# A change to a kernel

A Trainium2 kernel in raw Bass for eight cores. Each change is traced through the code before it is run; then its result is given, and at the end why.

## The inputs

The reference program's inputs, by name, type and shape, before any split over the cores:

~~~text
x: float32 [64, 128, 128]
adj: float32 [128, 128]
L0_gnn_Wg0: float32 [128, 128]
L0_gnn_bg0: float32 [128]
L0_gnn_Wg1: float32 [128, 128]
L0_gnn_bg1: float32 [128]
L0_gnn_Wih: float32 [4, 512, 128]
L0_gnn_Whh: float32 [4, 512, 128]
L0_gnn_bih: float32 [4, 512]
L0_gnn_bhh: float32 [4, 512]
L1_gnn_W1: float32 [128, 128]
L1_gnn_b1: float32 [128]
L1_gnn_W2: float32 [128, 128]
L1_gnn_b2: float32 [128]
L2_gnn_W: float32 [3, 128, 128]
L2_gnn_bias: float32 [128]
L3_gnn_Wqkv: float32 [128, 384]
L3_gnn_Wo: float32 [128, 128]
~~~

## The kernel

This version passes the check below. Parts that the changes do not touch are left out, as marked.

~~~python
from contextlib import ExitStack
import concourse.bass as bass
from concourse import mybir
F32 = mybir.dt.float32
ALU = mybir.AluOpType
ACT = mybir.ActivationFunctionType
AX = mybir.AxisListType
CORES = 8
N = 128
GB = 4
LANES = 2
GW = GB * N
SKIPS = 4
PTS = 8
H = N // 2
SEG = 16
BLOCK = 8
REFINE = 2
LN_EPS = 1e-5
NEG = -1e30
TINY = 1e-30
SPLIT = 1e-10
ZERO = 1e-8
LEAST = 1e-17
NONE = 1e-31
RESCALE = 4
SUMS_ON_VECTOR = N // 2
E2_MIN = 1e-14
CLUSTER = 0.25
GUARD = 1e-24
CLIP = 1e15
REC_MAX = 1e7
CUT = N // 8
EPS_LAPACK = 2.0 ** -24
NSTEP = N - 2
WIDTH = 4.0
FIRST_STEP = WIDTH / (N * PTS)
def build(nc, x, adj, Wg0, bg0, Wg1, bg1, Wih, Whh, bih, bhh, W1, b1, W2, b2, W3, b3, Wqkv, Wo, out):
    B = x.shape[0]
    assert B == LANES * GB
    T = B * N
    with ExitStack() as ctx:
        sbuf = lambda name, shape: ctx.enter_context(nc.sbuf_tensor(name, shape, F32))
        sem = lambda name: ctx.enter_context(nc.semaphore(name))
        bank = [ctx.enter_context(nc.psum_tensor(f"bank{i}", [128, 512], F32)) for i in range(8)]
        ident, ones, below, beside = (sbuf(n, [N, N]) for n in ("ident", "ones", "below", "beside"))
        iota_f, from_end = sbuf("iota_f", [N, N]), sbuf("from_end", [N, N])
        half_ident, off_diag = sbuf("half_ident", [N, N]), sbuf("off_diag", [N, N])
# ... lines 49 to 53 left out
        chosen = ctx.enter_context(nc.sbuf_tensor("chosen", [N, 8], mybir.dt.uint32))
        lap, deg_row, hs = sbuf("lap", [N, N]), sbuf("deg_row", [N, N]), sbuf("hs", [N, 8])
        BQ = sbuf("BQ", [N, 2, N])
# ... lines 57 to 66 left out
        QT = sbuf("QT", [N, N])
# ... lines 68 to 75 left out
        PAIRS = SEG // 2
# ... lines 77 to 82 left out
        QFB = sbuf("QFB", [N, 2, N])
        RFB = sbuf("RFB", [N, 2, N])
        gam, onehot, dxs = sbuf("gam", [N, N]), sbuf("onehot", [N, N]), sbuf("dxs", [N, N])
        zdn, zup, zt = sbuf("zdn", [N, N]), sbuf("zup", [N, N]), sbuf("zt", [N, N])
        AU, E, rec = sbuf("AU", [N, N]), sbuf("E", [N, N]), sbuf("rec", [N, N])
        es, sg = sbuf("es", [N, 64]), sbuf("sg", [N, 64])
        VT, U, UT = sbuf("VT", [N, N]), sbuf("U", [N, N]), sbuf("UT", [N, N])
# ... lines 90 to 97 left out
        NPG = 4 * SKIPS
# ... lines 99 to 112 left out
        G = matrices[:, 0:H // 2 * 8 * PTS].rearrange("p (j r c d f) -> p j r c d f", r=2, c=2, d=2, f=PTS)
        G2 = matrices[:, 0:4 * N].rearrange("p (j r c d) -> p j r c d", r=2, c=2, d=2)
        BLOCKS, ROWS = N // BLOCK, BLOCK + 4
# ... lines 116 to 125 left out
        e_vec, e_ten, e_pool = sem("e_vec"), sem("e_ten"), sem("e_pool")
# ... lines 127 to 134 left out
        NA = ("agg", "lin", "lin1", "mix")
# ... lines 136 to 142 left out
        lam_in, lam_out, vec_signed, vt_ready, eig_done = (sem(n) for n in
            ("lam_in", "lam_out", "vec_signed", "vt_ready", "eig_done"))
        vec_ready, rf_in, rf_AU, rf_S, rf_C, rf_UE, rf_EU, rf_chain = (sem(n) for n in
            ("vec_ready", "rf_in", "rf_AU", "rf_S", "rf_C", "rf_UE", "rf_EU", "rf_chain"))
        rf_gamma, basis_done, basis_copied, basis_squared = (sem(n) for n in
            ("rf_gamma", "basis_done", "basis_copied", "basis_squared"))
        NB = ("back", "agg", "lin", "lout", "spec", "split0", "split1", "split2", "mixs", "xT", "qk", "val", "score",
# ... lines 150 to 153 left out
        LN = [{n: sem(f"ln{i}_{n}") for n in ("in", "stat", "aggr", "ve", "rstd", "shift", "out")} for i in range(4)]
        first_out, out_stored = sem("first_out"), sem("out_stored")
        FUNC = {0: ACT.Sigmoid, 1: ACT.Sigmoid, 2: ACT.Tanh, 3: ACT.Sigmoid}
        ORDER = {3: (0, 2, 3), 4: (0, 2, 1, 3)}
        lanes = range(LANES)
        FIRST, SECOND = range(GB // 2), range(GB // 2, GB)
# ... lines 160 to 165 left out
        FILL_FROM, PIECES = 4, {"agg": GB, "lin": 2 * GB, "lin1": 2 * GB, "mix": GB}
# ... lines 167 to 171 left out
        WEIGHTS_FROM, PER_WEIGHT = at + 4, 3
        SETUPS = 3
# ... lines 174 to 181 left out
        CMP_BEFORE = 4
        def windows(p, L, s):
            v4 = hid[:, :].rearrange("p (b t) -> p b t", t=N)[:, L * GB:(L + 1) * GB, 0:N // p * p]
            return v4.rearrange("p b (w q) -> p b w q", q=p)[:, :, :, s]
# ... lines 186 to 213 left out
        def _(act):
            act.wait_ge(rows_done, 1)
            act.activation(rows_row[:, :], bank[6][0:1, 0:N], ACT.Copy).then_inc(rows_read, 1)
            def take_up(name, L):
                k, func = {"agg": (0, ACT.Copy), "lin": (1, ACT.Relu), "lin1": (0, ACT.Copy), "mix": (1, ACT.Relu)}[name]
                src = bank_conv(L, k)[:, :]
                dst = {"agg": aggA[L][:, :], "lin": linA[L], "lin1": lin1A[L], "mix": hid[:, L * GW:(L + 1) * GW]}[name]
                act.wait_ge(pA[name], L + 1)
                act.activation(dst, by_graph(src) if name.startswith("lin") else src, func).then_inc(rA[name], 1)
            def take_weight(i):
                if i < 8:
# ... lines 225 to 255 left out
            act.wait_ge(qt_done, 1)
            act.activation(QT[:, :], bank[7][:, N:2 * N], ACT.Copy).then_inc(qt_read, 1)
            act.wait_ge(levels_set, 1)
            act.activation(G[:, PAIRS:H // 2, 0, 0, :, :], spread_n(slice(PAIRS, H // 2)), ACT.Copy).then_inc(levels_spread, 1)
            def tanh(q, p, w, L):
                act.wait_ge(c_done, LANES * q + L + 1)
                act.activation(tanhc[L][:, 0:w], cell[L][:, 0:w], ACT.Tanh).then_inc(tanh_done, 1)
# ... lines 263 to 277 left out
            def first_norm(L):
                act.wait_ge(LN[0]["shift"], L + 1)
                for b in range(GB):
                    ins = act.activation(X1[L][:, b, :], bank1(L, 0)[:, b * N:(b + 1) * N], ACT.Identity,
                                         bias=shift[L][:, b:b + 1], scale=rstd[0][L][:, b:b + 1])
                ins.then_inc(LN[0]["out"], 1)
            first_norm(0)
            act.wait_ge(basis_done, 1)
            act.activation(zt[:, :], bank[1][:, 0:N], ACT.Copy).then_inc(basis_copied, 1)
            act.wait_ge(basis_copied, 1)
            act.activation(onehot[:, :], zt[:, :], ACT.Square).then_inc(basis_squared, 1)
            first_norm(1)
            def evac(src_bank, name, dst, k, L, func=ACT.Copy, **kw):
                act.wait_ge(pB[name], L + 1)
                act.activation(dst[L], by_graph(src_bank(L, k)[:, :]), func, **kw).then_inc(rB[name], 1)
            def exponentials(L):
                for b in range(GB):
                    if b in (FIRST[0], SECOND[0]):
                        act.wait_ge(sm_max, 2 * L + b // len(FIRST) + 1)
                    ins = act.activation(SC[L][:, b, :], SC[L][:, b, :], ACT.Exp, bias=smax[L][:, b:b + 1],
                                         accum_out=ssum[L][:, b:b + 1])
                ins.then_inc(sm_exp, 1)
# ... lines 300 to 325 left out
        def _(pool):
# ... lines 327 to 353 left out
            pool.wait_ge(e_pool, 3)
            pool.tensor_tensor(adj3T[:, 2 * N:3 * N], adjT[:, :], adj3T[:, 0:N], ALU.subtract).then_inc(e_pool, 1)
            pool.wait_ge(e_pool, 4)
            pool.tensor_tensor(adj3T[:, 2 * N:3 * N], adj3T[:, 2 * N:3 * N], adj3T[:, N:2 * N], ALU.subtract)\
# ... lines 358 to 363 left out
            def root(i, L):
                pool.wait_ge(LN[i]["ve"], L + 1)
                pool.tensor_tensor(rstd[i][L][:, :], ve[i][L][:, :], nhalf[:, 0:GB], ALU.pow).then_inc(LN[i]["rstd"], 1)
# ... lines 367 to 385 left out
        def _(pe):
            pe.wait_ge(const_ready, 6)
            pe.wait_ge(ld_adj, 16)
            pe.transpose(bank[0][:, 0:N], adj_sb[:, :], ident[:, :]).then_inc(e_ten, 1)
            pe.wait_ge(e_vec, 9)
            pe.matmul(bank[1][:, 0:N], ones[:, :], deg_row[:, :], start=True, stop=True).then_inc(e_ten, 1)
            pe.wait_ge(e_vec, 11)
            pe.transpose(bank[0][:, 0:N], lap[:, :], ident[:, :]).then_inc(e_ten, 1)
            pe.matmul(bank[6][0:1, 0:N], ones[:, 0:1], adjT[:, :], start=True, stop=True).then_inc(rows_done, 1)
            pe.wait_ge(e_vec, 14)
            pe.matmul(bank[7][:, 0:N], BQ[:, 0, 0:1].broadcast_to([N, N]), ident[:, :], start=True, stop=True)\
                .then_inc(e_ten, 1)
            pe.wait_ge(rows_read, 1)
            def convolutions():
# ... lines 400 to 436 left out
            def weights(i):
# ... lines 438 to 453 left out
                elif i == 9:
                    pe.wait_ge(wt_read, 6)
                    pe.matmul(bank_conv(0, 1)[:, 0:NPG], b_nat[:, 0, :], ident[0:NPG, 0:NPG], start=True, stop=False)
                    pe.matmul(bank_conv(0, 1)[:, 0:NPG], b_nat[:, 1, :], ident[0:NPG, 0:NPG], start=False, stop=True)\
                        .then_inc(setup_done, 1)
                else:
                    pe.wait_ge(wt_read, 8)
                    pe.wait_ge(setup_read, 1)
# ... lines 462 to 465 left out
            for k in range(NSTEP):
                q = k + 1
                z = 2 if k % RESCALE == RESCALE - 1 else 1
                pe.wait_ge(w_ready, k + 1)
                pe.matmul(bank_y[k % 2][:, q:N], prod[:, z:z + 1].broadcast_to([N, N]), BQ[:, 0, q:N], start=True, stop=True)\
                    .then_inc(y_done, 1)
                if k >= FILL_FROM:
                    next(conv, None)
                if k + 1 in weight_at:
                    weights(weight_at[k + 1])
# ... lines 476 to 481 left out
            for q, (p, s, nw, ng, n0) in enumerate(stages):
                w = GB * nw
                if q == CMP_BEFORE:
                    pe.wait_ge(cmp_ready, 1)
                    pe.matmul(bank[3][:, 0:N], ones[:, :], gam[:, :], start=True, stop=True).then_inc(cmp_summed, 1)
                    pe.wait_ge(cmp_ready, 2)
                    pe.matmul(bank[3][:, N:N + 1], gam[:, :], ones[:, 0:1], start=True, stop=True)
                    pe.matmul(bank[3][:, N + 1:N + 1 + PTS], onehot[:, :], cnt[:, :], start=True, stop=True)\
                        .then_inc(cmp_summed, 1)
# ... lines 491 to 505 left out
                            pe.matmul(out_k[k], WhhT[:, 4 * (p - 1) + gate, :], hprev[L][:, 0:w],
                                      start=False, stop=True).then_inc(gate_done, 1)
            pe.wait_ge(gate_read, gates_before)
            for L in lanes:
                pe.wait_ge(hid_copied, L + 1)
                for b in range(GB):
                    o = bank1(L, 0)[:, b * N:(b + 1) * N]
                    pe.matmul(o, HS[L][:, b, :], ident[:, :], start=True, stop=False)
                    mm = pe.matmul(o, ident[:, :], xs[L][:, b, :], start=False, stop=True)
                mm.then_inc(pB["back"], 1)
            def keep_clock(times, spare=1):
                for _ in range(times):
                    pe.matmul(bank[spare][:, 0:N], ident[:, :], ident[:, :], start=True, stop=True)
            pe.wait_ge(vec_ready, 1)
            pe.transpose(bank[3][:, 0:N], zt[:, :], ident[:, :]).then_inc(e_ten, 1)
            pe.wait_ge(lam_in, 1)
            pe.matmul(bank[7][:, 0:N], ones[:, :], deg_row[:, :], start=True, stop=True).then_inc(lam_out, 1)
            pe.wait_ge(vt_ready, 1)
            pe.matmul(bank[4][:, 0:N], QT[:, :], VT[:, :], start=True, stop=True).then_inc(e_ten, 1)
            pe.matmul(bank[5][:, 0:N], VT[:, :], QT[:, :], start=True, stop=True).then_inc(e_ten, 1)
            for r in range(REFINE):
                last = r == REFINE - 1
                pe.wait_ge(rf_in, 3 * r + 1)
                pe.matmul(bank[4][:, 0:N], lap[:, :], U[:, :], start=True, stop=True).then_inc(rf_AU, 1)
                pe.matmul(bank[3][:, 0:N], U[:, :], U[:, :], start=True, stop=True).then_inc(rf_S, 1)
                if last:
                    pe.matmul(bank[1][:, 0:N], U[:, :], BQ[:, 1, :], start=True, stop=True).then_inc(basis_done, 1)
                pe.wait_ge(rf_in, 3 * r + 2)
                pe.matmul(bank[5][:, 0:N], U[:, :], AU[:, :], start=True, stop=True).then_inc(rf_C, 1)
                pe.wait_ge(rf_gamma, r + 1)
                if not last:
                    pe.matmul(bank[4][:, 0:N], UT[:, :], gam[:, :], start=True, stop=False)
                pe.matmul(bank[6][:, 0:N], gam[:, :], UT[:, :], start=True, stop=False)
                pe.wait_ge(rf_in, 3 * r + 3)
                if not last:
                    pe.matmul(bank[4][:, 0:N], UT[:, :], E[:, :], start=False, stop=True).then_inc(rf_UE, 1)
                pe.matmul(bank[6][:, 0:N], E[:, :], UT[:, :], start=False, stop=True).then_inc(rf_EU, 1)
            keep_clock(4, 3)
            pe.wait_ge(vec_signed, 1)
            pe.transpose(bank[4][:, 0:N], UT[:, :], ident[:, :]).then_inc(e_ten, 1)
            pe.wait_ge(eig_done, 1)
            pe.wait_ge(e_pool, 6)
            def each(banks, name, k, L, lhsT, rhs, waits):
                for s in waits:
                    pe.wait_ge(s, L + 1)
                for b in range(GB):
                    o = banks(L, k)[:, b * N:(b + 1) * N]
                    if rhs is None:
                        mm = pe.transpose(o, lhsT[L][:, b, :], ident[:, :])
                    else:
                        mm = pe.matmul(o, lhsT[L][:, b, :], rhs(b), start=True, stop=True)
                mm.then_inc(pB[name], 1)
            def whole(banks, name, k, L, lhsT, src, waits):
                for s in waits:
                    pe.wait_ge(s, L + 1)
                pe.matmul(banks(L, k)[:, :], lhsT, flat(src[L]), start=True, stop=True).then_inc(pB[name], 1)
            adj_k = lambda k: (lambda b: adj3T[:, k * N:(k + 1) * N])
            def split(k, L):
                banks, place = ((bank2, 0), (bank2, 1), (bank1, 1))[k]
                each(banks, f"split{k}", place, L, X3, adj_k(k), [LN[1]["out"]])
            def mix_split(L):
                for k in range(3):
                    pe.wait_ge(rB[f"split{k}"], L + 1)
                for b in range(GB):
                    for k, Y in enumerate((Y0, Y1, Y2)):
                        mm = pe.matmul(bank2(L, 1)[:, b * N:(b + 1) * N], Y[L][:, b, :], W3_sb[:, k, :],
                                       start=k == 0, stop=k == 2)
                mm.then_inc(pB["mixs"], 1)
# ... lines 574 to 579 left out
            for L in lanes:
                whole(bank1, "spec", 0, L, UT[:, :], P2, [rB["lout"]])
            keep_clock(16)
            for k in range(3):
                split(k, 0)
# ... lines 585 to 589 left out
            def query_key(L):
                whole(bank2, "qk", 1, L, Wqk[:, :], XT, [rB["xT"]])
            def value(L):
                each(bank2, "val", 0, L, XT, lambda b: Wvo[:, :], [])
            def score(L):
                each(bank2, "score", 1, L, XM, lambda b: XT[L][:, b, :], [rB["qk"]])
            def attend_T(L):
                each(bank2, "attT", 0, L, SC, None, [sm_exp, rB["val"]])
            def attend(L):
                each(bank2, "att", 1, L, Y0, lambda b: VV[L][:, b, :], [rB["attT"]])
            each(bank2, "xT", 0, 0, X2, None, [LN[2]["out"]])
            query_key(0)
            value(0)
            score(0)
            each(bank2, "xT", 0, 1, X2, None, [LN[2]["out"]])
            query_key(1)
            value(1)
            attend_T(0)
            score(1)
            attend(0)
            keep_clock(8)
            attend_T(1)
            keep_clock(3)
            attend(1)
        @block.vector
        def _(v):
            n = [0]
            def step(ins):
                n[0] += 1
                ins.then_inc(e_vec, 1)
                v.wait_ge(e_vec, n[0])
# ... lines 621 to 623 left out
            step(v.scalar_tensor_tensor(lap[:, :], adj_sb[:, :], 1.0, ident[:, :], ALU.mult, ALU.mult,
                                        accum_out=hs[:, 2:3]))
            v.wait_ge(e_ten, 1)
            step(v.tensor_reduce(hs[:, 1:2], bank[0][:, 0:N], AX.X, ALU.add))
            step(v.scalar_tensor_tensor(hs[:, 5:6], hs[:, 0:1], hs[:, 1:2], hs[:, 2:3], ALU.add, ALU.subtract))
            step(v.tensor_scalar(hs[:, 3:4], hs[:, 5:6], TINY, None, ALU.max))
            step(v.tensor_copy(adjT[:, :], bank[0][:, 0:N]))
            step(v.scalar_tensor_tensor(lap[:, :], ident[:, :], hs[:, 5:6], adj_sb[:, :], ALU.mult, ALU.subtract))
            v.wait_ge(e_pool, 1)
            step(v.scalar_tensor_tensor(hs[:, 6:7], hs[:, 5:6], 0.0, hs[:, 4:5], ALU.is_gt, ALU.mult))
            step(v.tensor_scalar(deg_row[:, :], ident[:, :], hs[:, 6:7], None, ALU.mult))
            step(v.tensor_scalar(lap[:, :], lap[:, :], hs[:, 6:7], None, ALU.mult))
            v.wait_ge(e_ten, 2)
            step(v.tensor_tensor(lap[:, :], lap[:, :], bank[1][:, 0:N], ALU.mult))
            Bm, Q = BQ[:, 0, :], BQ[:, 1, :]
            step(v.tensor_copy(Q, ident[:, :]))
            v.wait_ge(e_ten, 3)
            step(v.tensor_tensor(lap[:, :], lap[:, :], bank[0][:, 0:N], ALU.add))
            step(v.scalar_tensor_tensor(Bm, lap[:, :], 0.5, beside[:, :], ALU.mult, ALU.add))
            step(v.tensor_scalar(lap[:, :], lap[:, :], 0.5, None, ALU.mult))
            v.memset(E_rep[:, N - 1:N], 0.0)
            for P in (polys, poly1):
# ... lines 646 to 650 left out
            v.memset(inv_gam[:, 0:1], 1.0)
            v.wait_ge(e_ten, 4)
            v.tensor_copy(xrow[0][:, :], bank[7][:, 0:N]).then_inc(x_ready, 1)
            own_count = 0
            def own(ins):
                nonlocal own_count
                own_count += 1
                ins.then_inc(hh_own, 1)
                return own_count
            def update_Q(x_q, k):
                v.wait_ge(upd_ready, k + 1)
                return own(v.scalar_tensor_tensor(Q[:, k + 1:N], x_q, upd[:, 1:2], Q[:, k + 1:N], ALU.mult, ALU.add))
            def update_B(x_q, k):
                v.scalar_tensor_tensor(Bm[:, k + 1:N], x_q, upd[:, 0:1], Bm[:, k + 1:N], ALU.mult, ALU.add)\
                    .then_inc(B_updated, 1)
            for k in range(NSTEP):
# ... lines 667 to 700 left out
                at_bv = own(v.scalar_tensor_tensor(minus_bv, norm2[:, :], half_turned, sumsq[:, :], ALU.mult, ALU.subtract))
                v.wait_ge(hh_own, at_signs)
                ins = v.scalar_tensor_tensor(beta, flipped, -0.5, norm2[:, :], ALU.add, ALU.mult)
                beta_made = (beta_set, k // RESCALE + 1) if rescale else (hh_own, own_count + 1)
# ... lines 705 to 755 left out
            v.tensor_scalar(level_n[:, 0, 1:N], NE2[:, 0:N - 1], E2_MIN, -1.0, ALU.max, ALU.mult)
            v.tensor_scalar(level_n[:, 1, :], NE2[:, ::-1], E2_MIN, -1.0, ALU.max, ALU.mult).then_inc(levels_set, 1)
            v.memset(es[:, 2:3], FIRST_STEP)
            step(v.tensor_scalar(es[:, 3:4], iota_p[:, :], WIDTH / N, es[:, 0:1], ALU.mult, ALU.add))
# ... lines 760 to 793 left out
                def __init__(self, sem):
                    self.sem, self.c = sem, 0
                def __call__(self, ins):
                    self.c += 1
                    ins.then_inc(self.sem, 1)
                    v.wait_ge(self.sem, self.c)
                def mark(self, ins):
                    self.c += 1
                    ins.then_inc(self.sem, 1)
                    return self.c
                def need(self, mark):
                    v.wait_ge(self.sem, mark)
                def end(self):
                    v.sem_clear(range(self.sem.num, self.sem.num + 1))
            def sweep(lstm_slots):
# ... lines 809 to 828 left out
                SEGS = H // SEG
                def neighbours(s_, half):
                    levels = slice(SEG // 2 * half, SEG // 2 * (half + 1))
                    lower, upper = (polys[:, s_, 1 + i + levels.start:1 + i + levels.stop, :] for i in range(2))
                    return v.tensor_tensor(cmpb[:, :, :].rearrange("p (s t d) f -> p s t (d f)", t=SEG, d=2)[:, s_, levels, :],
                                           lower, upper, ALU.mult)
                for i in range(5):
                    build(0, i)
                for s_ in range(SEGS):
                    P = polys[:, s_, :, :]
# ... lines 839 to 903 left out
            link.end()
            v.tensor_scalar(gam[:, :], iota_f[:, :], cnt[:, 0:1], None, ALU.is_ge).then_inc(cmp_ready, 1)
            next(lstm)
            next(lstm)
# ... lines 908 to 919 left out
            EARLY, LATE = (4, 5, 6, 7), (11, 12, 13, 14)
# ... lines 921 to 966 left out
            SEGMENTS = N // SEG
            UPPER, LOWER = (1, SEG // 2 + 2), (SEG // 2 + 2, SEG + 2)
            def guarded(s_):
                return link.mark(v.tensor_scalar(rpoly1[:, s_, 1:SEG + 2, :], poly1[:, s_, 1:SEG + 2, :], GUARD, None, ALU.add))
            def inverted(s_, levels):
                rp = rpoly1[:, s_, levels[0]:levels[1], :]
                return link.mark(v.reciprocal(rp, rp))
            def ratios(d, forth, segs):
                out = (QFB if forth else RFB)[:, d, ::1 if d == 0 else -1].rearrange("p (s t) -> p s t", t=SEG)[:, segs, :]
                here, following = slice(1, SEG + 1), slice(2, SEG + 2)
                over, under = (following, here) if forth else (here, following)
                return link.mark(v.tensor_tensor(out, poly1[:, segs, over, d], rpoly1[:, segs, under, d], ALU.mult))
            HALF = slice(0, SEGMENTS // 2)
            for s_ in range(SEGMENTS):
                P, start, half = poly1[:, s_, :, :], poly1[:, s_, 0:2, :], poly1[:, s_, BLOCK:BLOCK + 2, :]
                def block_terms(i):
                    return link.mark(v.tensor_tensor(
                        terms8[:, :, :, :], G8[:, 2 * s_ + i, 0:BLOCK, :, :],
                        P[:, BLOCK * i:BLOCK * i + 2, :].unsqueeze(1).broadcast_to([N, BLOCK, 2, 2]), ALU.mult))
                def block_state(i):
                    return link.mark(v.tensor_tensor(P[:, BLOCK * i + 2:BLOCK * i + BLOCK + 2, :], terms8[:, :, 0, :],
                                                     terms8[:, :, 1, :], ALU.add))
# ... lines 989 to 1003 left out
                link.need(at_state)
                at_mags = link.mark(v.scalar_tensor_tensor(mags[:, :, 0:2], half, -1.0, half, ALU.mult, ALU.max))
                at_terms = block_terms(1)
                link.need(at_mags)
                at_mag = link.mark(v.scalar_tensor_tensor(mags[:, 0, 0:2], mags[:, 0, 0:2], TINY, mags[:, 1, 0:2],
                                                          ALU.max, ALU.max))
                if s_ >= SEGMENTS - 2:
                    ratios(s_ % 2, False, HALF)
                link.need(at_terms)
                at_state = block_state(1)
                if s_ < SEGMENTS - 1:
                    link.need(at_mag)
                    at_scale = link.mark(v.reciprocal(scl[:, 0:2], mags[:, 0, 0:2]))
                if s_ > 0:
                    at_lower = inverted(s_ - 1, LOWER)
            REST = slice(SEGMENTS // 2, SEGMENTS)
# ... lines 1020 to 1025 left out
            link.need(at_forth)
            at_less = link.mark(v.tensor_tensor(gam[:, :], QFB[:, 1, :], dxs[:, :], ALU.subtract))
            ratios(0, False, REST)
            link.need(at_less)
            link(v.tensor_tensor(gam[:, :], gam[:, :], QFB[:, 0, :], ALU.add))
            at_sizes = link.mark(v.scalar_tensor_tensor(zt[:, :], gam[:, :], -1.0, gam[:, :], ALU.mult, ALU.max))
            at_clipped = link.mark(v.tensor_scalar(RFB[:, :, :], RFB[:, :, :], CLIP, -CLIP, ALU.min, ALU.max))
            link.need(at_sizes)
            at_least = link.mark(v.tensor_reduce(es[:, 8:9], zt[:, :], AX.X, ALU.min))
            link.need(at_clipped)
            v.scalar_tensor_tensor(AU[:, 1:N], RFB[:, 1, 1:N], -1.0, E_rep[:, 0:N - 1], ALU.mult, ALU.mult)
            link.need(at_least)
            at_smallest = link.mark(v.scalar_tensor_tensor(zt[:, :], zt[:, :], es[:, 8:9], from_end[:, :], ALU.is_le, ALU.mult))
            v.scalar_tensor_tensor(E[:, 0:N - 1], RFB[:, 0, 0:N - 1], -1.0, E_rep[:, 0:N - 1], ALU.mult, ALU.mult)
            link.need(at_smallest)
            link(v.tensor_reduce(es[:, 9:10], zt[:, :], AX.X, ALU.max))
            link(v.tensor_scalar(onehot[:, :], from_end[:, :], es[:, 9:10], None, ALU.is_equal))
            link.mark(v.tensor_tensor_scan(zdn[:, 1:N], AU[:, 1:N], onehot[:, 1:N], onehot[:, 0:1], ALU.mult, ALU.add))
            link.mark(v.tensor_tensor_scan(zup[:, N - 2::-1], E[:, N - 2::-1], onehot[:, N - 2::-1],
                                                   onehot[:, N - 1:N], ALU.mult, ALU.add))
            v.tensor_copy(zdn[:, 0:1], onehot[:, 0:1])
            at_ends = link.mark(v.tensor_copy(zup[:, N - 1:N], onehot[:, N - 1:N]))
            v.scalar_tensor_tensor(from_end[:, :], gam[:, :], 1.0, onehot[:, :], ALU.mult, ALU.mult, accum_out=es[:, 12:13])
            link.need(at_ends)
            link(v.tensor_tensor(zdn[:, :], zdn[:, :], onehot[:, :], ALU.subtract))
            link(v.tensor_tensor(zt[:, :], zdn[:, :], zup[:, :], ALU.add))
            v.scalar_tensor_tensor(gam[:, :], zt[:, :], 1.0, zt[:, :], ALU.mult, ALU.mult,
                                   accum_out=es[:, 10:11]).then_inc(z2_done, 1)
            def norm_stats(i, src, L, graphs=range(GB)):
                v.wait_ge(LN[i]["in"], L + 1)
                for b in graphs:
                    ins = v.bn_stats(stats[L][:, b, :], src[L][:, b, :])
                if GB - 1 in graphs:
                    ins.then_inc(LN[i]["stat"], 1)
            def first_stats(L, graphs):
                v.wait_ge(pB["back"], L + 1)
                for b in graphs:
                    ins = v.bn_stats(stats[L][:, b, :], bank1(L, 0)[:, b * N:(b + 1) * N])
                if GB - 1 in graphs:
                    ins.then_inc(LN[0]["stat"], 1)
            def norm_shift(i, L):
                v.wait_ge(LN[i]["rstd"], L + 1)
                v.scalar_tensor_tensor(shift[L][:, :], mv[i][L][:, :, 0], -1.0, rstd[i][L][:, :], ALU.mult, ALU.mult)\
                    .then_inc(LN[i]["shift"], 1)
            def norm_aggr(i, L):
                v.wait_ge(LN[i]["stat"], L + 1)
                for b in range(GB):
                    ins = v.bn_aggr(mv[i][L][:, b, :], stats[L][:, b, :])
                ins.then_inc(LN[i]["aggr"], 1)
            def norm_eps(i, L):
                v.wait_ge(LN[i]["aggr"], L + 1)
                v.tensor_scalar(ve[i][L][:, :], mv[i][L][:, :, 1], LN_EPS, None, ALU.add).then_inc(LN[i]["ve"], 1)
            def norm_scale(i, src, dst, L, graphs=range(GB)):
                v.wait_ge(LN[i]["rstd"], L + 1)
                for b in graphs:
                    ins = v.tensor_scalar(dst[L][:, b, :], src[L][:, b, :], mv[i][L][:, b, 0:1],
                                          rstd[i][L][:, b:b + 1], ALU.subtract, ALU.mult)
                if GB - 1 in graphs:
                    ins.then_inc(LN[i]["out"], 1)
            lam_row = bank[7][:, 0:N]
            couplings = E_rep[:, CUT - 1:N - 1:CUT]
            sgn_E, sums, half_sgn_v, quarters, halves, torn, least_torn, sign = (
                sg[:, i:j] for i, j in ((0, 7), (7, 14), (14, 21), (21, 25), (25, 27), (27, 30), (30, 31), (31, 32)))
            right_quarter, right_half, cut_holds = (chosen[:, i:j] for i, j in ((0, 2), (2, 3), (3, 6)))
            link = Link(rf_chain)
            v.wait_ge(z2_done, 1)
            link.mark(v.reciprocal(es[:, 13:14], es[:, 10:11]))
            at_sign_E = link.mark(v.tensor_scalar(sgn_E, couplings, 0.0, 2.0, ALU.is_ge, ALU.mult))
            first_stats(0, range(1))
            link.need(at_sign_E - 1)
            at_shift = link.mark(v.tensor_tensor(es[:, 13:14], es[:, 13:14], es[:, 12:13], ALU.mult))
            link.need(at_sign_E)
            at_sign_E = link.mark(v.tensor_scalar(sgn_E, sgn_E, -1.0, None, ALU.add))
            link.need(at_shift)
            at_shift = link.mark(v.tensor_scalar(es[:, 13:14], es[:, 13:14], es[:, 2:3], es[:, 18:19], ALU.min, ALU.max))
            v.wait_ge(root_done, 1)
            v.tensor_scalar(zt[:, :], zt[:, :], es[:, 11:12], None, ALU.mult).then_inc(vec_ready, 1)
            link.need(at_shift)
            link(v.tensor_tensor(es[:, 5:6], es[:, 13:14], es[:, 5:6], ALU.add))
            v.tensor_scalar(deg_row[:, :], ident[:, :], es[:, 5:6], es[:, 14:15], ALU.mult, ALU.mult).then_inc(lam_in, 1)
            at_lam = link.mark(v.tensor_tensor(es[:, 16:17], es[:, 5:6], es[:, 14:15], ALU.mult))
            v.wait_ge(e_ten, 5)
            v.tensor_copy(VT[:, :], bank[3][:, 0:N]).then_inc(vt_ready, 1)
            first_stats(0, range(1, GB))
            link.need(at_lam)
            v.wait_ge(lam_out, 1)
            at_differences = link.mark(v.tensor_scalar(rec[:, :], lam_row, es[:, 16:17], GUARD, ALU.subtract, ALU.add))
            at_least = link.mark(v.tensor_scalar(least_torn, lam_row[:, N - 1:N], 8 * EPS_LAPACK / 2 ** 0.5, es[:, 15:16],
                                                 ALU.mult, ALU.mult))
            v.wait_ge(e_ten, 6)
            v.tensor_copy(U[:, :], bank[4][:, 0:N]).then_inc(rf_in, 1)
            norm_aggr(0, 0)
            for r in range(REFINE):
                v.wait_ge(rf_in, 3 * r + 1)
                at_Ulam = link.mark(v.tensor_tensor(zdn[:, :], U[:, :], lam_row, ALU.mult))
                if r == 0:
                    link.need(at_differences)
                    link.mark(v.reciprocal(rec[:, 0:H], rec[:, 0:H]))
                    v.wait_ge(e_ten, 7)
                    at_UT = link.mark(v.tensor_copy(UT[:, :], bank[5][:, 0:N]))
                else:
                    v.wait_ge(rf_EU, r)
                    at_UT = link.mark(v.tensor_tensor(UT[:, :], UT[:, :], bank[6][:, 0:N], ALU.add))
                    first_stats(1, SECOND)
                v.wait_ge(rf_AU, r + 1)
                link.need(at_Ulam)
                v.tensor_tensor(AU[:, :], bank[4][:, 0:N], zdn[:, :], ALU.subtract).then_inc(rf_in, 1)
                if r == 0:
                    norm_eps(0, 0)
                    at_rec = link.mark(v.reciprocal(rec[:, H:N], rec[:, H:N]))
                v.wait_ge(rf_S, r + 1)
                v.scalar_tensor_tensor(gam[:, :], bank[3][:, 0:N], -0.5, half_ident[:, :], ALU.mult, ALU.add)\
                    .then_inc(rf_gamma, 1)
                if r == 0:
                    link.need(at_rec)
                    at_rec = link.mark(v.tensor_scalar(rec[:, :], rec[:, :], REC_MAX, -REC_MAX, ALU.min, ALU.max))
                    link.need(at_rec)
                else:
                    norm_aggr(0, 1)
                    norm_eps(0, 1)
                    v.wait_ge(basis_copied, 1)
                    at_sums = link.mark(v.tensor_tensor(sums, zt[:, CUT:N:CUT], sgn_E, ALU.mult))
                    link.need(at_sums)
                    at_sums = link.mark(v.tensor_tensor(sums, sums, zt[:, CUT - 1:N - 1:CUT], ALU.add))
                v.wait_ge(rf_C, r + 1)
                at_E = link.mark(v.tensor_tensor(E[:, :], bank[5][:, 0:N], rec[:, :], ALU.mult))
                if r > 0:
                    link.need(at_sums)
                    at_torn = link.mark(v.tensor_tensor(torn, sums[:, 1:6:2], couplings[:, 1:6:2], ALU.mult))
                link.need(at_E)
                at_square = link.mark(v.tensor_tensor(zup[:, :], E[:, :], E[:, :], ALU.mult))
                v.wait_ge(rf_gamma, r + 1)
                at_E = link.mark(v.tensor_tensor(E[:, :], E[:, :], gam[:, :], ALU.subtract))
                link.need(at_square)
                at_near = link.mark(v.scalar_tensor_tensor(zup[:, :], zup[:, :], CLUSTER ** 2, off_diag[:, :], ALU.is_le,
                                                           ALU.mult))
                if r > 0:
                    link.need(at_torn)
                    at_torn = link.mark(v.tensor_tensor(torn, torn, torn, ALU.mult))
                link.need(at_E)
                link.need(at_near)
                v.tensor_tensor(E[:, :], E[:, :], zup[:, :], ALU.mult).then_inc(rf_in, 1)
                if r == 0:
                    link.need(at_least)
                    at_least = link.mark(v.tensor_tensor(least_torn, least_torn, least_torn, ALU.mult))
                    norm_shift(0, 0)
                    first_stats(1, FIRST)
                    v.wait_ge(rf_UE, r + 1)
                    v.tensor_tensor(U[:, :], U[:, :], bank[4][:, 0:N], ALU.add).then_inc(rf_in, 1)
            v.wait_ge(basis_squared, 1)
            at_quarters = link.mark(v.tensor_reduce(quarters, onehot[:, :].rearrange("p (q i) -> p q i", q=4), AX.X, ALU.add))
            at_signs = link.mark(v.tensor_scalar(half_sgn_v, sums, 0.0, 0.5, ALU.is_ge, ALU.subtract))
            link.need(at_torn)
            link.need(at_least)
            at_holds = link.mark(v.tensor_tensor(cut_holds, torn, least_torn.broadcast_to([N, 3]), ALU.is_gt))
            link.need(at_quarters)
            at_right = link.mark(v.tensor_tensor(right_quarter, quarters[:, 1::2], quarters[:, 0::2], ALU.is_gt))
            at_halves = link.mark(v.tensor_tensor(halves, quarters[:, 0::2], quarters[:, 1::2], ALU.add))
            link.need(at_signs)
            link.need(at_right)
            at_first = link.mark(v.copy_predicated(half_sgn_v[:, 0::4], right_quarter, half_sgn_v[:, 2::4]))
            link.need(at_halves)
            at_right = link.mark(v.tensor_tensor(right_half, halves[:, 1:2], halves[:, 0:1], ALU.is_gt))
            link.need(at_holds)
            link.need(at_first)
            link(v.copy_predicated(half_sgn_v[:, 0::4], cut_holds[:, 0::2], half_sgn_v[:, 1::4]))
            link.need(at_right)
            link(v.copy_predicated(half_sgn_v[:, 0:1], right_half, half_sgn_v[:, 4:5]))
            link(v.copy_predicated(half_sgn_v[:, 0:1], cut_holds[:, 1:2], half_sgn_v[:, 3:4]))
            at_sign = link.mark(v.tensor_scalar(sign, half_sgn_v[:, 0:1], -2.0, None, ALU.mult))
            link.need(at_UT)
            link.need(at_sign)
            at_signed = link.mark(v.tensor_scalar(zdn[:, :], UT[:, :], sign, None, ALU.mult))
            norm_shift(0, 1)
            v.wait_ge(rf_EU, REFINE)
            link.need(at_signed)
            v.scalar_tensor_tensor(UT[:, :], bank[6][:, 0:N], sign, zdn[:, :], ALU.mult, ALU.add).then_inc(vec_signed, 1)
            v.wait_ge(e_ten, 8)
            v.tensor_copy(U[:, :], bank[4][:, 0:N]).then_inc(eig_done, 1)
            v.wait_ge(eig_done, 1)
            v.wait_ge(ld_w, 16 * 8)
            link(v.tensor_reduce(es[:, 59:60], U[:, :], AX.X, ALU.add))
            v.tensor_scalar(U_b2[:, :], b2_rep[:, :], es[:, 59:60], None, ALU.mult).then_inc(eig_done, 1)
            def add_up(name, i, banks, k, src, dst, bias, L):
                v.wait_ge(pB[name], L + 1)
                v.wait_ge(bias, L + 1)
                v.tensor_tensor(dst[L], by_graph(banks(L, k)[:, :]), src[L], ALU.add).then_inc(LN[i]["in"], 1)
                norm_stats(i, dst, L)
            def spread(i, L):
                norm_aggr(i, L)
                norm_eps(i, L)
            add_up("spec", 1, bank1, 0, X1, X1, bias2_added, 0)
            spread(1, 0)
# ... lines 1219 to 1226 left out
            for L in lanes:
# ... lines 1228 to 1231 left out
                v.wait_ge(pB["score"], L + 1)
                halves_of = lambda a: [a[:, g[0]:g[-1] + 1] for g in (FIRST, SECOND)]
                for h, (scores, masked, least) in enumerate(zip(*map(halves_of, (by_graph(bank2(L, 1)[:, :]), SC[L],
                                                                                 smax[L])))):
                    v.scalar_tensor_tensor(masked, scores, N ** -0.5, mask[:, :].unsqueeze(1).broadcast_to([N, GB // 2, N]),
                                           ALU.mult, ALU.add).then_inc(sm_in, 1)
                    v.wait_ge(sm_in, 2 * L + h + 1)
                    v.tensor_reduce(least, masked, AX.X, ALU.max, negate=True).then_inc(sm_max, 1)
            def weigh(L):
                v.wait_ge(sm_exp, L + 1)
                v.reciprocal(srec[L][:, :], ssum[L][:, :]).then_inc(sm_rec, 1)
            def attended(L):
                v.wait_ge(sm_rec, L + 1)
                v.wait_ge(pB["att"], L + 1)
                for b in range(GB):
                    ins = v.scalar_tensor_tensor(X2[L][:, b, :], bank2(L, 1)[:, b * N:(b + 1) * N],
                                                 srec[L][:, b:b + 1], X2[L][:, b, :], ALU.mult, ALU.add)
                ins.then_inc(LN[3]["in"], 1)
            def last_shift(L):
                v.wait_ge(LN[3]["rstd"], L + 1)
                v.scalar_tensor_tensor(shift[L][:, :], mv[3][L][:, :, 0], -1.0, rstd[3][L][:, :], ALU.mult, ALU.mult)\
                    .then_inc(LN[3]["shift"], 1)
# ... lines 1254 to 1261 left out
            spread(3, 1)
            norm_scale(3, X2, OUTB, 0, SECOND)
            last_shift(1)
            norm_scale(3, X2, OUTB, 1, SECOND)
SPLIT_INPUT = "x"
INPUTS = ("x", "adj", "L0_gnn_Wg0", "L0_gnn_bg0", "L0_gnn_Wg1", "L0_gnn_bg1", "L0_gnn_Wih", "L0_gnn_Whh", "L0_gnn_bih",
          "L0_gnn_bhh", "L1_gnn_W1", "L1_gnn_b1", "L1_gnn_W2", "L1_gnn_b2", "L2_gnn_W", "L2_gnn_bias", "L3_gnn_Wqkv",
          "L3_gnn_Wo")
def kernel(**inputs):
# ... lines 1271 to 1277 left out
    for name in INPUTS:
        whole = np.ascontiguousarray(inputs[name])
        parts = [whole[c * graphs:(c + 1) * graphs] if name == SPLIT_INPUT else whole for c in range(CORES)]
        for in_map, part in zip(in_maps, parts):
            in_map[f"in_{name}"] = np.ascontiguousarray(part)
        args.append(nc.dram_tensor(f"in_{name}", parts[0].shape, mybir.dt.from_np(whole.dtype), kind="ExternalInput").ap())
    args.append(nc.dram_tensor("out", (graphs, N, N), F32, kind="ExternalOutput").ap())
# ... lines 1285 to 1288 left out
~~~

## The check

Each version is built for the chip and then run in the instruction-level simulator with its race detector on. The run must end, and the outputs must be finite and agree with the reference within bounds. A version can fail by a data race, a semaphore race, a deadlock, NaN or inf, wrong values, a read of memory that it has not written, or a refusal by the build. The simulator fills memory that was never written with NaN and refuses most reads of bytes that still belong to an earlier tile.

## Change 1, to the kernel above

~~~diff
--- before.py
+++ after.py
@@ -518,20 +518,23 @@
                     pe.matmul(bank[spare][:, 0:N], ident[:, :], ident[:, :], start=True, stop=True)
             pe.wait_ge(vec_ready, 1)
             pe.transpose(bank[3][:, 0:N], zt[:, :], ident[:, :]).then_inc(e_ten, 1)
+            pe.wait_ge(vt_ready, 1)
+            pe.matmul(bank[4][:, 0:N], QT[:, :], VT[:, :], start=True, stop=True).then_inc(e_ten, 1)
             pe.wait_ge(lam_in, 1)
             pe.matmul(bank[7][:, 0:N], ones[:, :], deg_row[:, :], start=True, stop=True).then_inc(lam_out, 1)
-            pe.wait_ge(vt_ready, 1)
-            pe.matmul(bank[4][:, 0:N], QT[:, :], VT[:, :], start=True, stop=True).then_inc(e_ten, 1)
-            pe.matmul(bank[5][:, 0:N], VT[:, :], QT[:, :], start=True, stop=True).then_inc(e_ten, 1)
+            pe.matmul(bank[6][:, 0:N], VT[:, :], QT[:, :], start=True, stop=True).then_inc(e_ten, 1)
             for r in range(REFINE):
                 last = r == REFINE - 1
                 pe.wait_ge(rf_in, 3 * r + 1)
                 pe.matmul(bank[4][:, 0:N], lap[:, :], U[:, :], start=True, stop=True).then_inc(rf_AU, 1)
-                pe.matmul(bank[3][:, 0:N], U[:, :], U[:, :], start=True, stop=True).then_inc(rf_S, 1)
                 if last:
                     pe.matmul(bank[1][:, 0:N], U[:, :], BQ[:, 1, :], start=True, stop=True).then_inc(basis_done, 1)
+                else:
+                    pe.matmul(bank[3][:, 0:N], U[:, :], U[:, :], start=True, stop=True).then_inc(rf_S, 1)
                 pe.wait_ge(rf_in, 3 * r + 2)
                 pe.matmul(bank[5][:, 0:N], U[:, :], AU[:, :], start=True, stop=True).then_inc(rf_C, 1)
+                if last:
+                    pe.matmul(bank[3][:, 0:N], U[:, :], U[:, :], start=True, stop=True).then_inc(rf_S, 1)
                 pe.wait_ge(rf_gamma, r + 1)
                 if not last:
                     pe.matmul(bank[4][:, 0:N], UT[:, :], gam[:, :], start=True, stop=False)
@@ -540,9 +543,10 @@
                 if not last:
                     pe.matmul(bank[4][:, 0:N], UT[:, :], E[:, :], start=False, stop=True).then_inc(rf_UE, 1)
                 pe.matmul(bank[6][:, 0:N], E[:, :], UT[:, :], start=False, stop=True).then_inc(rf_EU, 1)
-            keep_clock(4, 3)
+            keep_clock(8, 3)
             pe.wait_ge(vec_signed, 1)
             pe.transpose(bank[4][:, 0:N], UT[:, :], ident[:, :]).then_inc(e_ten, 1)
+            keep_clock(3, 3)
             pe.wait_ge(eig_done, 1)
             pe.wait_ge(e_pool, 6)
             def each(banks, name, k, L, lhsT, rhs, waits):
@@ -1084,8 +1088,8 @@
                     ins.then_inc(LN[i]["out"], 1)
             lam_row = bank[7][:, 0:N]
             couplings = E_rep[:, CUT - 1:N - 1:CUT]
-            sgn_E, sums, half_sgn_v, quarters, halves, torn, least_torn, sign = (
-                sg[:, i:j] for i, j in ((0, 7), (7, 14), (14, 21), (21, 25), (25, 27), (27, 30), (30, 31), (31, 32)))
+            sgn_E, sums, signs, quarters, halves, torn, least_torn = (
+                sg[:, i:j] for i, j in ((0, 7), (7, 14), (14, 21), (21, 25), (25, 27), (27, 30), (30, 31)))
             right_quarter, right_half, cut_holds = (chosen[:, i:j] for i, j in ((0, 2), (2, 3), (3, 6)))
             link = Link(rf_chain)
             v.wait_ge(z2_done, 1)
@@ -1115,91 +1119,87 @@
             v.wait_ge(e_ten, 6)
             v.tensor_copy(U[:, :], bank[4][:, 0:N]).then_inc(rf_in, 1)
             norm_aggr(0, 0)
-            for r in range(REFINE):
-                v.wait_ge(rf_in, 3 * r + 1)
-                at_Ulam = link.mark(v.tensor_tensor(zdn[:, :], U[:, :], lam_row, ALU.mult))
-                if r == 0:
-                    link.need(at_differences)
-                    link.mark(v.reciprocal(rec[:, 0:H], rec[:, 0:H]))
-                    v.wait_ge(e_ten, 7)
-                    at_UT = link.mark(v.tensor_copy(UT[:, :], bank[5][:, 0:N]))
-                else:
-                    v.wait_ge(rf_EU, r)
-                    at_UT = link.mark(v.tensor_tensor(UT[:, :], UT[:, :], bank[6][:, 0:N], ALU.add))
-                    first_stats(1, SECOND)
-                v.wait_ge(rf_AU, r + 1)
-                link.need(at_Ulam)
-                v.tensor_tensor(AU[:, :], bank[4][:, 0:N], zdn[:, :], ALU.subtract).then_inc(rf_in, 1)
-                if r == 0:
-                    norm_eps(0, 0)
-                    at_rec = link.mark(v.reciprocal(rec[:, H:N], rec[:, H:N]))
-                v.wait_ge(rf_S, r + 1)
-                v.scalar_tensor_tensor(gam[:, :], bank[3][:, 0:N], -0.5, half_ident[:, :], ALU.mult, ALU.add)\
-                    .then_inc(rf_gamma, 1)
-                if r == 0:
-                    link.need(at_rec)
-                    at_rec = link.mark(v.tensor_scalar(rec[:, :], rec[:, :], REC_MAX, -REC_MAX, ALU.min, ALU.max))
-                    link.need(at_rec)
-                else:
-                    norm_aggr(0, 1)
-                    norm_eps(0, 1)
-                    v.wait_ge(basis_copied, 1)
-                    at_sums = link.mark(v.tensor_tensor(sums, zt[:, CUT:N:CUT], sgn_E, ALU.mult))
-                    link.need(at_sums)
-                    at_sums = link.mark(v.tensor_tensor(sums, sums, zt[:, CUT - 1:N - 1:CUT], ALU.add))
-                v.wait_ge(rf_C, r + 1)
-                at_E = link.mark(v.tensor_tensor(E[:, :], bank[5][:, 0:N], rec[:, :], ALU.mult))
-                if r > 0:
-                    link.need(at_sums)
-                    at_torn = link.mark(v.tensor_tensor(torn, sums[:, 1:6:2], couplings[:, 1:6:2], ALU.mult))
-                link.need(at_E)
-                at_square = link.mark(v.tensor_tensor(zup[:, :], E[:, :], E[:, :], ALU.mult))
-                v.wait_ge(rf_gamma, r + 1)
-                at_E = link.mark(v.tensor_tensor(E[:, :], E[:, :], gam[:, :], ALU.subtract))
-                link.need(at_square)
-                at_near = link.mark(v.scalar_tensor_tensor(zup[:, :], zup[:, :], CLUSTER ** 2, off_diag[:, :], ALU.is_le,
-                                                           ALU.mult))
-                if r > 0:
-                    link.need(at_torn)
-                    at_torn = link.mark(v.tensor_tensor(torn, torn, torn, ALU.mult))
-                link.need(at_E)
-                link.need(at_near)
-                v.tensor_tensor(E[:, :], E[:, :], zup[:, :], ALU.mult).then_inc(rf_in, 1)
-                if r == 0:
-                    link.need(at_least)
-                    at_least = link.mark(v.tensor_tensor(least_torn, least_torn, least_torn, ALU.mult))
-                    norm_shift(0, 0)
-                    first_stats(1, FIRST)
-                    v.wait_ge(rf_UE, r + 1)
-                    v.tensor_tensor(U[:, :], U[:, :], bank[4][:, 0:N], ALU.add).then_inc(rf_in, 1)
+            v.wait_ge(rf_in, 1)
+            at_Ulam = link.mark(v.tensor_tensor(zdn[:, :], U[:, :], lam_row, ALU.mult))
+            link.need(at_differences)
+            link.mark(v.reciprocal(rec[:, 0:H], rec[:, 0:H]))
+            v.wait_ge(rf_AU, 1)
+            link.need(at_Ulam)
+            v.tensor_tensor(AU[:, :], bank[4][:, 0:N], zdn[:, :], ALU.subtract).then_inc(rf_in, 1)
+            v.wait_ge(e_ten, 7)
+            at_UT = link.mark(v.tensor_copy(UT[:, :], bank[6][:, 0:N]))
+            norm_eps(0, 0)
+            at_rec = link.mark(v.reciprocal(rec[:, H:N], rec[:, H:N]))
+            v.wait_ge(rf_S, 1)
+            link.need(at_UT)
+            v.scalar_tensor_tensor(gam[:, :], bank[3][:, 0:N], -0.5, half_ident[:, :], ALU.mult, ALU.add).then_inc(rf_gamma, 1)
+            link.need(at_rec)
+            at_rec = link.mark(v.tensor_scalar(rec[:, :], rec[:, :], REC_MAX, -REC_MAX, ALU.min, ALU.max))
+            v.wait_ge(rf_C, 1)
+            link.need(at_rec)
+            link(v.tensor_tensor(E[:, :], bank[5][:, 0:N], rec[:, :], ALU.mult))
+            at_square = link.mark(v.tensor_tensor(zup[:, :], E[:, :], E[:, :], ALU.mult))
+            v.wait_ge(rf_gamma, 1)
+            link.mark(v.tensor_tensor(E[:, :], E[:, :], gam[:, :], ALU.subtract))
+            link.need(at_square)
+            at_near = link.mark(v.scalar_tensor_tensor(zup[:, :], zup[:, :], CLUSTER ** 2, off_diag[:, :], ALU.is_le, ALU.mult))
+            at_least = link.mark(v.tensor_tensor(least_torn, least_torn, least_torn, ALU.mult))
+            link.need(at_near)
+            v.tensor_tensor(E[:, :], E[:, :], zup[:, :], ALU.mult).then_inc(rf_in, 1)
+            norm_shift(0, 0)
+            first_stats(1, FIRST)
+            v.wait_ge(rf_UE, 1)
+            v.tensor_tensor(U[:, :], U[:, :], bank[4][:, 0:N], ALU.add).then_inc(rf_in, 1)
+            v.wait_ge(rf_in, 4)
+            at_Ulam = link.mark(v.tensor_tensor(zdn[:, :], U[:, :], lam_row, ALU.mult))
+            v.wait_ge(rf_EU, 1)
+            at_UT = link.mark(v.tensor_tensor(UT[:, :], UT[:, :], bank[6][:, 0:N], ALU.add))
+            first_stats(1, SECOND)
+            v.wait_ge(rf_AU, 2)
+            link.need(at_Ulam)
+            v.tensor_tensor(AU[:, :], bank[4][:, 0:N], zdn[:, :], ALU.subtract).then_inc(rf_in, 1)
+            norm_aggr(0, 1)
+            norm_eps(0, 1)
+            v.wait_ge(basis_copied, 1)
+            link(v.tensor_tensor(sums, zt[:, CUT:N:CUT], sgn_E, ALU.mult))
+            at_sums = link.mark(v.tensor_tensor(sums, sums, zt[:, CUT - 1:N - 1:CUT], ALU.add))
+            v.wait_ge(rf_S, 2)
+            link.need(at_UT)
+            v.scalar_tensor_tensor(gam[:, :], bank[3][:, 0:N], -0.5, half_ident[:, :], ALU.mult, ALU.add).then_inc(rf_gamma, 1)
+            v.wait_ge(rf_C, 2)
+            at_E = link.mark(v.tensor_tensor(E[:, :], bank[5][:, 0:N], rec[:, :], ALU.mult))
+            link.need(at_sums)
+            link.mark(v.tensor_tensor(torn, sums[:, 1:6:2], couplings[:, 1:6:2], ALU.mult))
+            at_signs = link.mark(v.tensor_scalar(signs, sums, 0.0, 0.5, ALU.is_ge, ALU.subtract))
+            link.need(at_E)
+            at_square = link.mark(v.tensor_tensor(zup[:, :], E[:, :], E[:, :], ALU.mult))
+            v.wait_ge(rf_gamma, 2)
+            link.mark(v.tensor_tensor(E[:, :], E[:, :], gam[:, :], ALU.subtract))
+            link.need(at_square)
+            at_near = link.mark(v.scalar_tensor_tensor(zup[:, :], zup[:, :], CLUSTER ** 2, off_diag[:, :], ALU.is_le, ALU.mult))
             v.wait_ge(basis_squared, 1)
             at_quarters = link.mark(v.tensor_reduce(quarters, onehot[:, :].rearrange("p (q i) -> p q i", q=4), AX.X, ALU.add))
-            at_signs = link.mark(v.tensor_scalar(half_sgn_v, sums, 0.0, 0.5, ALU.is_ge, ALU.subtract))
+            link.need(at_near)
+            v.tensor_tensor(E[:, :], E[:, :], zup[:, :], ALU.mult).then_inc(rf_in, 1)
+            at_torn = link.mark(v.tensor_tensor(torn, torn, torn, ALU.mult))
+            link.need(at_quarters)
+            at_signs = link.mark(v.tensor_scalar(signs, signs, -2.0, None, ALU.mult))
+            link.mark(v.tensor_tensor(right_quarter, quarters[:, 1::2], quarters[:, 0::2], ALU.is_gt))
+            at_halves = link.mark(v.tensor_tensor(halves, quarters[:, 0::2], quarters[:, 1::2], ALU.add))
             link.need(at_torn)
-            link.need(at_least)
             at_holds = link.mark(v.tensor_tensor(cut_holds, torn, least_torn.broadcast_to([N, 3]), ALU.is_gt))
-            link.need(at_quarters)
-            at_right = link.mark(v.tensor_tensor(right_quarter, quarters[:, 1::2], quarters[:, 0::2], ALU.is_gt))
-            at_halves = link.mark(v.tensor_tensor(halves, quarters[:, 0::2], quarters[:, 1::2], ALU.add))
-            link.need(at_signs)
+            link.need(at_halves)
+            at_first = link.mark(v.copy_predicated(signs[:, 0::4], right_quarter, signs[:, 2::4]))
+            at_right = link.mark(v.tensor_tensor(right_half, halves[:, 1:2], halves[:, 0:1], ALU.is_gt))
             link.need(at_right)
-            at_first = link.mark(v.copy_predicated(half_sgn_v[:, 0::4], right_quarter, half_sgn_v[:, 2::4]))
-            link.need(at_halves)
-            at_right = link.mark(v.tensor_tensor(right_half, halves[:, 1:2], halves[:, 0:1], ALU.is_gt))
-            link.need(at_holds)
-            link.need(at_first)
-            link(v.copy_predicated(half_sgn_v[:, 0::4], cut_holds[:, 0::2], half_sgn_v[:, 1::4]))
-            link.need(at_right)
-            link(v.copy_predicated(half_sgn_v[:, 0:1], right_half, half_sgn_v[:, 4:5]))
-            link(v.copy_predicated(half_sgn_v[:, 0:1], cut_holds[:, 1:2], half_sgn_v[:, 3:4]))
-            at_sign = link.mark(v.tensor_scalar(sign, half_sgn_v[:, 0:1], -2.0, None, ALU.mult))
-            link.need(at_UT)
-            link.need(at_sign)
-            at_signed = link.mark(v.tensor_scalar(zdn[:, :], UT[:, :], sign, None, ALU.mult))
+            link(v.copy_predicated(signs[:, 0::4], cut_holds[:, 0::2], signs[:, 1::4]))
+            at_side = link.mark(v.copy_predicated(signs[:, 0:1], right_half, signs[:, 4:5]))
             norm_shift(0, 1)
-            v.wait_ge(rf_EU, REFINE)
-            link.need(at_signed)
-            v.scalar_tensor_tensor(UT[:, :], bank[6][:, 0:N], sign, zdn[:, :], ALU.mult, ALU.add).then_inc(vec_signed, 1)
+            v.wait_ge(rf_EU, 2)
+            v.tensor_tensor(UT[:, :], UT[:, :], bank[6][:, 0:N], ALU.add)
+            link.need(at_side)
+            link(v.copy_predicated(signs[:, 0:1], cut_holds[:, 1:2], signs[:, 3:4]))
+            v.tensor_scalar(UT[:, :], UT[:, :], signs[:, 0:1], None, ALU.mult).then_inc(vec_signed, 1)
             v.wait_ge(e_ten, 8)
             v.tensor_copy(U[:, :], bank[4][:, 0:N]).then_inc(eig_done, 1)
             v.wait_ge(eig_done, 1)
~~~

### Trace

1. The diff, hunk by hunk.
 - PE, before refinement: the `bank[4]` product moves ahead of `lam_in` and the `bank[7]` product. The `VT, QT` product goes to `bank[6]` instead of `bank[5]`.
 - PE, loop: for r=1 the `U, U` product into `bank[3]` (`rf_S`) moves after the `bank[5]` product.
 - PE, after the loop: `keep_clock(8, 3)` replaces `keep_clock(4, 3)`, and `keep_clock(3, 3)` is new after the transpose into `bank[4]`.
 - Vector names: `signs` at `sg[14:21]` replaces `half_sgn_v`; `sign` is dropped.
 - Vector: the refinement loop is unrolled with reordered marks. The sign is applied after adding `bank[6]` to `UT`. Scaling by -2.0 comes before the selections.

2. Does the new PE order deadlock? Vector increments `lam_in`, then waits `e_ten` 5, which the transpose of `zt` gives after `vec_ready`. It then copies VT and increments `vt_ready`. PE takes `vt_ready`, gives `e_ten` 6, finds `lam_in` at 1, gives `lam_out`, then `e_ten` 7. Vector waits `lam_out`, `e_ten` 6 and later `e_ten` 7. No vector wait before `vt_ready` needs `lam_out`, so there is no cycle, and counts 5, 6, 7 keep their meaning.

3. Is `bank[6]` free at its earlier write? PE has passed `rows_read` and `gate_read` at `gates_before`. The bank maps are in left-out lines. `bank1(L, 0)` holds the `back` results until `first_norm(1)`, later than the old loop's `bank[6]` writes, so it cannot be bank 6 in code that passed. Between the new and the old first write of bank 6, the printed lines show no other user.

4. `bank[6]` after that, r=0. Vector waits `e_ten` 7 and copies it to `UT` under `at_UT`. It does `link.need(at_UT)` before the `gam` instruction that raises `rf_gamma` to 1. PE writes `bank[6]` from `gam, UT` only after `rf_gamma` 1. This closes both the overwrite of the bank and PE's read of `UT`, which formerly hung on the order of instructions before `gam`.

5. `rf_in` counts: copy U 1, AU 2, E 3, U 4, AU 5, E 6. PE waits 1, 2, 3 for r=0 and 4, 5, 6 for r=1. `rf_AU`, `rf_S`, `rf_C`, `rf_EU` reach 1 then 2; `rf_UE` reaches 1 only. The vector waits match.

6. Vector, r=0, data on `link`.
 - `rec[:, 0:H]` is inverted after `link.need(at_differences)`; the second half follows. `at_rec` is the later one, so its wait covers both halves before the clamp.
 - `E = bank[5] * rec` follows `rf_C` 1 and the clamp, and `link(...)` waits for it. `zup` reads E. `E - gam` follows `rf_gamma` 1.
 - Does `E*zup` see the subtraction? The subtraction is marked before `at_near`, so waiting for `at_near` covers it, all being on one in-order engine.
 - `least_torn` is squared without its own wait, but the full `link` on E has already passed the earlier `at_least`.

7. r=0 into r=1. `U + bank[4]` follows `rf_UE` 1; PE's earlier reads of U precede that product in PE order. PE rewrites `bank[4]` after `rf_in` 4. Vector waits `rf_EU` 1 before changing `UT`, and no later write of `gam` or `E` precedes that wait. So PE has finished reading all three.

8. r=1, the moved S product. Could vector's wait on `rf_S` 2 block? PE needs `rf_in` 5, given by the AU subtraction, which vector issues before it waits `basis_copied` and `rf_S` 2. `basis_done` comes before PE's `rf_in` 5 wait. Scalar reaches the basis copy after `first_norm(0)`, whose shift comes from `norm_shift(0, 0)`, already issued. No cycle exists. `bank[3]` was last read by the r=0 `gam`, and PE has passed `rf_gamma` 1.
 - `bank[6]` in r=1: `link.need(at_UT)` stands before the second `gam`, so vector's read is over when PE sees `rf_gamma` 2. The same order protects `UT`.

9. Sums and signs. `sums` is made in two chained steps, the second marked `at_sums` and awaited. `torn` reads columns 1, 3, 5, three elements. `signs` is seven wide. Vector waits `basis_squared` before reading `onehot`, and scalar's read of `zt` is under its own `basis_copied` wait.

10. Number the marks from `at_quarters` = q. Torn square q+1, signs scale q+2, `right_quarter` q+3, `halves` q+4, `cut_holds` q+5, `at_first` q+6, `right_half` q+7.
 - The torn product and the first `signs` write come before `at_square`, already awaited.
 - `link.need(at_quarters)` precedes the readers of `quarters`.
 - `cut_holds` follows q+1.
 - `at_first` waits q+4, covering the scaled signs and `right_quarter`. `signs[:, 0::4]` is columns 0, 4; `2::4` is 2, 6; the mask has two columns.
 - `right_half` reads `halves`, covered by q+4.
 - Then q+7 is awaited, covering q+5 and q+6. The next copy uses masks 0, 2 and columns 1, 5, and is awaited in full. `at_side` reads column 4 after that.

11. The unmarked `v.tensor_tensor(UT[:, :], UT[:, :], bank[6][:, 0:N], ALU.add)`: does the final scaling race with it? `link.need(at_side)` alone does not cover it. The following `link(v.copy_predicated(signs[:, 0:1], cut_holds[:, 1:2], ...))` is issued after it and awaited. The Trainium skill's tensor-engine page states that VectorE's queue is strict FIFO, and the vector page says that one intervening DVE op plus a wait removes the stale read. The unmarked `AU` and `E` coefficient writes before the scans have the same form: a later `link` wait orders them. So the scaling reads the finished `UT` and the finished sign. `rf_EU` 2 ensures PE has ended its reads of `UT` and its writes of `bank[6]`.

12. Values. Old: `bank6*s + UT*s` with `s = -2*half`. New: `(UT + bank6)*s`, with all seven candidates scaled by -2 first. Selecting commutes with exact scaling of ±0.5, so s is the same ±1. The selections keep their order: quarter, cut 0/2, half, cut 1.

13. Filler matmuls. `bank[3]` was last read by the second `gam`; PE passed `rf_gamma` 2 before them. The three new ones run while vector copies from `bank[4]`, a different bank, so no collision. The transpose into `bank[4]` follows `vec_signed`, after the AU read of that bank.

14. Legality. `copy_predicated` keeps the same mask tile and shapes; every vector operation has at most one PSUM tensor (`U*lam_row`, `UT+bank[6]`, `bank[5]*rec`). Whether another `signs` exists in left-out lines cannot be seen; in the printed lines nothing else uses `signs`, `half_sgn_v` or `sign`.

15. Weighing. The steps above find no wait unmet and no access unordered. The riskiest new access is the final scaling's read of `UT` after the unmarked add, closed by the awaited `copy_predicated` behind it. Next is PE's overwrite of `bank[6]`, closed by `link.need(at_UT)` before each `gam`. The remaining risk lies in the unseen bank map and names. The forecast is that this version passes.

Verdict before the run: it passes the check (chance of passing: 90 in 100).

### Result

The version passed the check.

## Why change 1 passed

A near version failed with a data race:

~~~text
PsumBankConflict: PSUM bank conflict (core 0): PE WRITE(bank5) and the earlier DVE READ(bank5) both use PSUM bank 5, partitions 0-31, and nothing orders them: the earlier instruction is DVE instruction #2632 and engine PE is only synchronized with DVE instructions through #2631.
Prior Instruction I-7204 : DVE TensorCopy wait:S[e_ten]>=7 out=[dt.float32@UT_set:[[128, 128], [1, 128]]] in=[dt.float32@bank5_set:[[512, 128], [1, 128]]]  update:S[rf_chain]++1
[cut]
~~~

From that version to this one:

~~~diff
--- before.py
+++ after.py
@@ -523,5 +523,5 @@
             pe.wait_ge(lam_in, 1)
             pe.matmul(bank[7][:, 0:N], ones[:, :], deg_row[:, :], start=True, stop=True).then_inc(lam_out, 1)
-            pe.matmul(bank[5][:, 0:N], VT[:, :], QT[:, :], start=True, stop=True).then_inc(e_ten, 1)
+            pe.matmul(bank[6][:, 0:N], VT[:, :], QT[:, :], start=True, stop=True).then_inc(e_ten, 1)
             for r in range(REFINE):
                 last = r == REFINE - 1
@@ -1128,5 +1128,5 @@
             v.tensor_tensor(AU[:, :], bank[4][:, 0:N], zdn[:, :], ALU.subtract).then_inc(rf_in, 1)
             v.wait_ge(e_ten, 7)
-            at_UT = link.mark(v.tensor_copy(UT[:, :], bank[5][:, 0:N]))
+            at_UT = link.mark(v.tensor_copy(UT[:, :], bank[6][:, 0:N]))
             norm_eps(0, 0)
             at_rec = link.mark(v.reciprocal(rec[:, H:N], rec[:, H:N]))
~~~

The change could most easily have broken at the `UT` copy. The new order issues `v.tensor_tensor(AU[:, :], bank[4][:, 0:N], zdn[:, :], ALU.subtract).then_inc(rf_in, 1)` before `at_UT = link.mark(v.tensor_copy(UT[:, :], bank[6][:, 0:N]))`. PE passes `pe.wait_ge(rf_in, 3 * r + 2)` on that increment and at once writes `bank[5]`, so nothing has yet told PE that the copy is over.

In the near version the copy read `bank[5]`. The message names that read as DVE #2632, with PE synchronized only through #2631, which is likely the AU subtraction.

Here the product lies in `bank[6]`. PE next writes that bank from `gam` and `UT`, after `rf_gamma` reaches 1, and `link.need(at_UT)` stands before the instruction that gives that increment. The passing kernel kept `bank[5]` safely because there the copy was issued before the AU subtraction, whose `rf_in` increment then covered it.

The rule comes from the message and agrees with the PSUM page: two engines' accesses to one bank and quadrant need an order between them.

On a chip. No chip run of this version is shown, and a pass in the simulator leaves that open.

The trace in hindsight. The forecast was right. Steps 3 and 4 decided it: `bank[6]` has no other printed user there, and `link.need(at_UT)` precedes the `rf_gamma` increment that lets PE overwrite it. The trace did not say that `bank[5]` would have failed behind `rf_in` 2. One sentence of step 11 is false as a citation: the vector page says that the semaphore or one intervening DVE op each removes the stale read, not that both are needed together. The step's conclusion stands. Step 3 leaned on the unprinted bank map and step 14 on unprinted names; the pass settles both for this check. It also settles step 11's unmarked `UT` add for the simulator.

To carry over. When a PSUM read is moved behind an instruction whose increment releases another engine, check which bank that engine writes next, and that the increment it waits on comes after the read is complete.
